# A change to a kernel

A Trainium2 kernel in raw Bass. Each change is traced through the code before it is run; then its result is given, and at the end why.

## The inputs

The reference program's inputs, by name, type and shape:

~~~text
x: float32 [8, 128, 256]
ctx_2048: float32 [8, 128, 256]
mask_Bx1x2048_fk1: float32 [8, 1, 256]
mask_BxS2_bk0: bool [8, 128]
L0_attn_Wq: float32 [256, 256]
L0_attn_bq: float32 [256]
L0_attn_Wk: float32 [256, 256]
L0_attn_bk: float32 [256]
L0_attn_Wv: float32 [256, 256]
L0_attn_bv: float32 [256]
L0_attn_Wo: float32 [256, 256]
L0_attn_bo: float32 [256]
L0_xattn_Wq: float32 [128, 128]
L0_xattn_bq: float32 [128]
L0_xattn_Wk: float32 [128, 128]
L0_xattn_bk: float32 [128]
L0_xattn_Wv: float32 [128, 128]
L0_xattn_bv: float32 [128]
L0_ffn_w_gate: float32 [1024, 256]
L0_ffn_w_up: float32 [1024, 256]
L0_ffn_w_down: float32 [256, 1024]
L1_attn_Wq: float32 [256, 256]
L1_attn_Wk: float32 [256, 256]
L1_attn_Wv: float32 [256, 256]
L1_attn_Wo: float32 [256, 256]
L1_attn_bo: float32 [256]
L1_xattn_wq: float32 [256, 256]
L1_xattn_bq: float32 [256]
L1_xattn_wkv: float32 [512, 256]
L1_xattn_bkv: float32 [512]
L1_xattn_wp: float32 [256, 256]
L1_xattn_bp: float32 [256]
L1_ffn_w_gate: float32 [1024, 256]
L1_ffn_w_up: float32 [1024, 256]
L1_ffn_w_down: float32 [256, 1024]
L2_attn_Wq: float32 [256, 256]
L2_attn_Wk: float32 [256, 256]
L2_attn_Wv: float32 [256, 256]
L2_attn_Wo: float32 [256, 256]
L2_ffn_Wg: float32 [8, 256]
L2_ffn_W1: float32 [896, 256]
L2_ffn_W2: float32 [256, 896]
L2_ffn_W3: float32 [896, 256]
L2_ffn_A1: float32 [8, 32, 256]
L2_ffn_B1: float32 [8, 896, 32]
L2_ffn_A2: float32 [8, 32, 896]
L2_ffn_B2: float32 [8, 256, 32]
L2_ffn_A3: float32 [8, 32, 256]
L2_ffn_B3: float32 [8, 896, 32]
L3_attn_Wq: float32 [256, 256]
L3_attn_Wkv: float32 [256, 128]
L3_attn_Wo: float32 [256, 256]
L3_attn_bo: float32 [256]
L3_xattn_ssm_kernel: float32 [16, 256]
L3_xattn_D: float32 [16]
L3_ffn_w1: float32 [682, 256]
L3_ffn_w3: float32 [682, 256]
L3_ffn_w2: float32 [256, 682]
~~~

## The kernel

This version passes the check below. Parts that the changes do not touch are left out, as marked.

~~~python
from contextlib import ExitStack
import concourse.bass as bass
from concourse import mybir
F32 = mybir.dt.float32
BF = mybir.dt.bfloat16
FR = mybir.dt.float32r
I32 = mybir.dt.int32
U32 = mybir.dt.uint32
U8 = mybir.dt.uint8
ALU = mybir.AluOpType
ACT = mybir.ActivationFunctionType
AX = mybir.AxisListType.X
B, S, D, H = 8, 128, 256, 16
MAGIC = 12582912.0
EXPONENT = 0x7F800000
Q_PARTS = (0, 1, 2, 0, 1, 0)
K_PARTS = (0, 0, 0, 1, 1, 2)
NSTAGE = 12
class Lane:
    def __init__(self, sem):
        self.sem, self.n, self.ops = sem, 0, []
    def __call__(self, f, *after, tick=True):
        if tick:
            self.n += 1
        self.ops.append((f, after, tick))
        return (self.sem, self.n) if tick else None
    def play(self, eng):
        seen = {}
        def wait(after):
            for t in after:
                if t is None:
                    continue
                if isinstance(t, list):
                    wait(t)
                elif seen.get(id(t[0]), 0) < t[1]:
                    seen[id(t[0])] = t[1]
                    eng.wait_ge(t[0], t[1])
        for f, after, tick in self.ops:
# ... lines 39 to 43 left out
    def __init__(self, bufs):
        self.bufs, self.free, self.at = bufs, [[] for _ in bufs], -1
    def take(self):
        self.at = (self.at + 1) % len(self.bufs)
        free, self.free[self.at] = self.free[self.at], None
        assert free is not None
        return self.at, self.bufs[self.at], free
    def done(self, i, *tokens):
        self.free[i] = list(tokens)
def build(nc, IN, OUT, stop=NSTAGE):
    ctx = ExitStack()
    with ctx:
        def sb(name, shape, dt=F32):
            return ctx.enter_context(nc.sbuf_tensor(name, shape, dt))
        def sem(name):
            return ctx.enter_context(nc.semaphore(name))
        V, A, PL, PE = (Lane(sem(n)) for n in ("s_vec", "s_act", "s_pool", "s_pe"))
        SP = Lane(None)
        loads = {}
        def dma(name, out, in_, *after):
            if name not in loads:
                loads[name] = [sem("d_" + name), 0]
            s = loads[name]
            s[1] += 16
            SP(lambda e: e.dma_start(out, in_).then_inc(s[0], 16), *after, tick=False)
            return (s[0], s[1])
        def mm(out, lhsT, rhs, start, stop, *after, tick=False):
            return PE(lambda e: e.matmul(out, lhsT, rhs, start=start, stop=stop, skip_group_check=True),
                      *after, tick=tick)
        def tr(out, in_, ident, *after, tick=False):
            return PE(lambda e: e.transpose(out, in_, ident), *after, tick=tick)
        psum = [ctx.enter_context(nc.psum_tensor(f"bank{i}", [128, 512], F32)) for i in range(8)]
# ... lines 76 to 118 left out
        def shared(suffix, kinds):
            with ExitStack() as c:
                return [c.enter_context(nc.sbuf_tensor(n + suffix, shape, dt)) for n, (shape, dt) in
                        zip(("oT", "QS", "KS", "wB"), kinds)]
        oT, QS, KS, wB = shared("", (([128, 2, B * S], F32), ([128, H, B * S], BF), ([128, H, B * S], BF),
                                     ([128, 8192], F32)))
        oTr, QSr, KSr, wBr = shared("r", (([128, 2, B * S], FR), ([128, 8192], FR), ([128, 8192], FR),
                                          ([128, 8192], FR)))
        G = KS[:, :, :].rearrange("p h t -> p (h t)").bitcast(F32)
        G2 = QS[:, :, :].rearrange("p h t -> p (h t)").bitcast(F32)
        ctok = oT[:, :, :].rearrange("p c t -> p (c t)").rearrange("p (b d) -> p b d", b=B)
        scr = {n: nc.dram_tensor(n, (3, 128 * 2048), BF, kind="Internal").ap() for n in ("scrq", "scrk")}
        scrm = nc.dram_tensor("scrm", (1, 2048), BF, kind="Internal").ap()
        scr["scrk4"] = nc.dram_tensor("scrk4", (3, 64 * 1024), BF, kind="Internal").ap()
# ... lines 133 to 138 left out
        def load(name, region, off, src, shape, *after):
            buf = {"A": wA, "B": wB}.get(region, region) if isinstance(region, str) else region
            n = 1
            for k in shape:
                n *= k
            dst = buf[:, off:off + n]
            if len(shape) == 2:
                dst = dst.rearrange("p (a b) -> p a b", a=shape[0])
                src = src.rearrange("(a p) b -> p a b", p=128)
            return dst, dma(name, dst, src, *after)
        W, later = {}, []
        def load_next():
            if later:
                key, f = later.pop(0)
                W[key] = f()
        t_mh = V(lambda e: e.memset(mhalf[:, :], -0.5))
        hfree = [[] for _ in range(4)]
        def layernorm(bs):
            return ln_scale(bs, ln_stats(bs))
        def ln_stats(bs):
            g0, g1 = bs[0], bs[-1] + 1
            for b in bs:
                t = V(lambda e, b=b: e.bn_stats(stats[:, b, :], x[:, b, :]), xt[b])
                t = V(lambda e, b=b: e.bn_aggr(mv[:, b, :], stats[:, b, :]), t)
            t = V(lambda e: e.tensor_scalar(ve[:, g0:g1], mv[:, g0:g1, 1], 1e-5, None, ALU.add), t)
            return PL(lambda e: e.tensor_tensor(rstd[:, g0:g1], ve[:, g0:g1], mhalf[:, g0:g1], ALU.pow), t, t_mh)
        def ln_scale(bs, t):
            th = {}
            for b in bs:
                th[b] = V(lambda e, b=b: e.tensor_scalar(
                    hr[:, b % 4, :], x[:, b, :], mv[:, b, 0:1], rstd[:, b:b + 1], ALU.subtract, ALU.mult),
                    t, hfree[b % 4])
            return th
        def to_features(src, th, dst, pairs, *after, ring=banks, off=0):
            out = {}
            for p in pairs:
                i, bk, fr = ring.take()
                for k, b in enumerate((2 * p, 2 * p + 1)):
                    for c in range(2):
                        tp = tr(bk[:, k * 256 + c * 128:k * 256 + c * 128 + 128],
                                src[:, b % 4, c * 128:c * 128 + 128], ident[:, :], fr, th[b], t_c0,
                                tick=(k + c == 2))
                    hfree[b % 4] = [tp]
                hfree[(2 * p) % 4] = [tp]
                t = A(lambda e, bk=bk, p=p: e.copy(
                    dst[:, :, p * 256 - off:p * 256 + 256 - off].rearrange("q c (b t) -> q b c t", b=2),
                    bk[:, :].rearrange("q (b c t) -> q b c t", b=2, c=2)), tp, *after)
                ring.done(i, t)
                out[2 * p] = out[2 * p + 1] = t
            return out
        lnt = {}
        def features(hf, dst, ring=banks, ahead=True):
            if hf == 0:
                lnt.clear()
                lnt.update(layernorm(range(0, 4)))
            elif not ahead:
                lnt.update(layernorm(range(4, 8)))
            tT = to_features(hr, lnt, dst, (2 * hf, 2 * hf + 1), ring=ring)
            if hf == 0 and ahead:
                lnt.update(layernorm(range(4, 8)))
            return tT
        ready, begun = {}, set()
        def pair_features(p):
            begun.add(p)
            t = ln_stats(range(2 * p, 2 * p + 2))
            yield
            th = ln_scale(range(2 * p, 2 * p + 2), t)
            yield
            ready.update(to_features(hr, th, hT, (p,)))
        def half_features(hf):
            todo = [[p for p in (2 * n, 2 * n + 1) if p not in begun] for n in range(2)]
            if hf == 0 and todo[0]:
                lnt.update(layernorm(range(2 * todo[0][0], 2 * todo[0][-1] + 2)))
            if todo[hf]:
                ready.update(to_features(hr, lnt, hT, todo[hf]))
            if hf == 0 and todo[1]:
                lnt.update(layernorm(range(2 * todo[1][0], 2 * todo[1][-1] + 2)))
            if hf == 1:
                begun.clear()
            return ready
        def add_bias(bc, th, t_b):
            for b in range(B):
                xt[b] = [PL(lambda e, b=b: e.tensor_tensor(x[:, b, :], x[:, b, :], bc[:, :], ALU.add), th[b], t_b)]
        def residual(p, i, bk, tp):
            t = V(lambda e: e.tensor_tensor(x[:, 2 * p:2 * p + 2, :], x[:, 2 * p:2 * p + 2, :],
                                            bk[:, :].rearrange("q (b d) -> q b d", b=2), ALU.add),
                  tp, xt[2 * p], xt[2 * p + 1])
            banks.done(i, t)
            xt[2 * p] = xt[2 * p + 1] = [t]
            return t
        def down(p, src, nk, w, t_src, t_w):
            i, bk, fr = banks.take()
            for k, b in enumerate((2 * p, 2 * p + 1)):
                for c in range(nk):
                    tp = mm(bk[:, k * 256:k * 256 + 256], src[:, c, b * S:b * S + S], w[:, c, :], c == 0,
                            c == nk - 1, fr, t_src, t_w, tick=(c == nk - 1 and k == 1))
            residual(p, i, bk, tp)
            return tp
# ... lines 237 to 266 left out
        def stack_read(*args):
            g = stack_steps(*args)
            while True:
                try:
                    next(g)
                except StopIteration as end:
                    return end.value
# ... lines 274 to 276 left out
        def advance():
            for g in list(active):
                try:
                    next(g)
                except StopIteration:
                    active.remove(g)
        def begin(head, steps, started=False):
            if not started:
                for _ in head(0):
                    pass
            active.append(head(1))
            for _ in range(steps):
                advance()
        def attention(bs, nt, kr, kc, mrow, kv, scale, t_stack, t_v, place, use, t_free, mask=None, maskT=None,
                      beside=None, ended=None):
            N = 128 * nt
# ... lines 293 to 297 left out
            def rows_unit(b, u):
# ... lines 299 to 310 left out
                for k in range(hpb):
                    h = g * hpb + k
                    tp = mm(bk[:, k * N:k * N + N], QS[0:kr, h, cq + tc * 128:cq + tc * 128 + 128],
                            KS[0:kr, kv(h), ck:ck + N], first, k == hpb - 1, fr, t_stack[b],
                            tick=(k == hpb - 1))
                    first = False
# ... lines 317 to 365 left out
            def cols_unit(b, u):
# ... lines 367 to 374 left out
                for k in range(hpb):
                    h = g * hpb + k
                    tp = mm(bk[:, k * N:k * N + N], KS[0:kc, kv(h), ck + s_ * 128:ck + s_ * 128 + 128],
                            QS[0:kc, h, cq:cq + N], first, k == hpb - 1, fr, t_stack[b], t_max[b],
                            tick=(k == hpb - 1))
                    first = False
# ... lines 381 to 390 left out
            def norm(b, jj, bi, ub, tpv):
                ui, ut, uf = Uring.take()
                t = A(lambda e: e.copy(ut[:, :], ub[:, :]), tpv, uf)
                ubanks.done(bi, t)
                yield
                i, bk, fr = banks.take()
                for q in range(4):
                    s_ = q * 128 if nt == 1 else (q % 2) * 256 + (q // 2) * 128
                    tp = tr(bk[:, q * 128:q * 128 + 128], ut[:, s_:s_ + 128], ident[:, :], fr, t, tick=(q == 3))
                Uring.done(ui, tp)
                yield from use(b, jj, i, bk, tp)
# ... lines 402 to 416 left out
        def heads16(b, i, bk, tp):
            s_ = b % 2
            v = bk[:, :].rearrange("p (h r) -> p h r", r=32)
            t = V(lambda e: e.reciprocal(rec[:, s_, :], v[:, :, 16]), tp, recfree[s_])
            t = V(lambda e: e.tensor_tensor(ot[:, s_, :].rearrange("p (h d) -> p h d", d=16), v[:, :, 0:16],
                                            rec[:, s_, :].unsqueeze(2).broadcast_to([128, 16, 16]), ALU.mult),
                  t, otfree[s_])
            recfree[s_] = t
            banks.done(i, t)
            return t
        def to_oT(b, t_o, *after):
            i, bk, fr = banks.take()
            for c in range(2):
                tp = tr(bk[:, c * 128:c * 128 + 128], ot[:, b % 2, c * 128:c * 128 + 128], ident[:, :], fr, t_o,
                        tick=(c == 1))
            otfree[b % 2] = [tp]
            t = A(lambda e: e.copy(oT[:, :, b * S:b * S + S], bk[:, 0:256].rearrange("p (c t) -> p c t", c=2)),
                  tp, *after)
            banks.done(i, t)
            return t
# ... lines 437 to 441 left out
            def _(e):
                SP.play(e)
                for s_, n in loads.values():
                    e.wait_ge(s_, n)
            @block.vector
            def _(e):
                V.play(e)
            @block.scalar
            def _(e):
                A.play(e)
            @block.gpsimd
            def _(e):
                PL.play(e)
            @block.tensor
            def _(e):
                PE.play(e)
# ... lines 458 to 481 left out
        K0 = scr["scrk"].rearrange("p (f t) -> f p t", t=2048)
        t_stack, t_v = {}, {}
        def l0x_kv(hf):
            t_k = []
            for p in (2 * hf, 2 * hf + 1):
                i, bk, fr = banks.take()
                tp = mm(bk[:, :], xwk, ctok[:, 2 * p:2 * p + 2, :], True, True, fr, t_xw, t_ctok, tick=True)
                t_k.append(split3(bk[:, :], bias[:, 7:8], K0[:, :, p * 512:p * 512 + 512], tp, i, t_bias)[0])
            for b in range(4 * hf, 4 * hf + 4):
                i, bk, fr = banks.take()
                for s_ in range(2):
                    tp = mm(bk[:, s_ * 128:s_ * 128 + 128], ctok[:, b, s_ * 128:s_ * 128 + 128], xwv, True, True, fr,
                            t_xw, t_ctok, tick=(s_ == 1))
                ri, rt, rf = Rring.take()
                t = V(lambda e, rt=rt, bk=bk: e.tensor_tensor(
                    rt[:, 0:256].rearrange("p (s o) -> p s o", s=2), bk[:, 0:256].rearrange("p (s o) -> p s o", s=2),
                    b2_bc[:, 0:128].unsqueeze(1).broadcast_to([128, 2, 128]), ALU.add), tp, rf, t_xw)
                banks.done(i, t)
                for s_ in range(2):
                    o = (b * 2 + s_) * 168
                    t2 = PL(lambda e, rt=rt, o=o, b=b, s_=s_: e.tensor_scalar(
                        vaug[:, o:o + 144].rearrange("p (h r) -> p h r", r=9)[:, :, 0:8],
                        rt[:, s_ * 128:s_ * 128 + 128].rearrange("p (h d) -> p h d", d=8),
                        smc[:, b * 2 + s_:b * 2 + s_ + 1], None, ALU.mult), t, t_va, t_sm0)
                Rring.done(ri, t2)
                t_v[b] = t2
            t_kk = stack_read(f"l0ks{hf}", KS, "scrk", K_PARTS, 8, H, hf * 1024, 1024, 2048, 64 * hf, t_k)
            return t_kk
        kvs = G2.rearrange("p (c t) -> p c t", t=B * S)
        th = {}
        t_ctxv = {}
        for hf in range(2):
            tT = features(hf, hT)
            th = lnt
            c0 = hf * 512
            for ec in range(2):
                zs = []
                for w in (wq, wk, wv):
                    i, bk, fr = banks.take()
                    for dc in range(2):
                        tp = mm(bk[:, :], w[:, dc, ec * 128:ec * 128 + 128], hT[:, dc, c0:c0 + 512], dc == 0, dc == 1,
                                fr, t_w0, tT[4 * hf], tT[4 * hf + 2], tick=(dc == 1))
                    zs.append((i, bk, tp))
                phi = []
                for n, (i, bk, tp) in enumerate(zs[:2]):
                    bcol = bias[:, 2 * n + ec:2 * n + ec + 1]
                    ri, rt, rf = Rring.take()
                    ei, eb, ef = Ering.take()
                    t0 = A(lambda e, eb=eb, bk=bk, bcol=bcol: e.activation(eb[:, :], bk[:, :], ACT.Exp, bias=bcol,
                                                                           scale=1.0), tp, ef, t_bias)
                    t1 = V(lambda e, rt=rt, bk=bk, bcol=bcol: e.tensor_scalar(rt[:, :], bk[:, :], bcol, 0.0, ALU.add,
                                                                              ALU.max), tp, t0, rf, t_bias)
                    banks.done(i, t0, t1)
                    t2 = V(lambda e, rt=rt, eb=eb: e.scalar_tensor_tensor(out=eb[:, :], in0=eb[:, :], scalar=1.0,
                                                                          in1=rt[:, :], op0=ALU.min, op1=ALU.add),
                           t0, t1)
                    Rring.done(ri, t2)
                    phi.append((ei, eb, t2))
                i, bk, tp = zs[2]
                ki, kb, kt = phi[1]
                bcol = bias[:, 4 + ec:5 + ec]
                t3 = V(lambda e, kb=kb, bk=bk, bcol=bcol: e.scalar_tensor_tensor(
                    out=kb[:, :], in0=bk[:, :], scalar=bcol, in1=kb[:, :], op0=ALU.add, op1=ALU.mult), tp, kt)
                banks.done(i, t3)
                ts = []
                for b in range(4 * hf, 4 * hf + 4):
                    ts.append(V(lambda e, b=b, kb=kb, ec=ec: e.tensor_tensor_scan(
                        kvs[:, ec, b * S:b * S + S], ones[:, :], kb[:, (b % 4) * S:(b % 4) * S + S], 0.0,
                        ALU.mult, ALU.add), t3, t_c0))
                Ering.done(ki, ts[-1])
                qi, qb, qt = phi[0]
                t4 = V(lambda e, qb=qb, ec=ec, c0=c0: e.scalar_tensor_tensor(
                    out=kvs[:, 2 + ec, c0:c0 + 512], in0=qb[:, :], scalar=0.25, in1=kvs[:, ec, c0:c0 + 512],
                    op0=ALU.mult, op1=ALU.mult), ts, qt)
                Ering.done(qi, t4)
                t_ctxv[hf] = t4
        add_bias(bo_bc, th, t_bo)
        t_kk = [l0x_kv(0), l0x_kv(1)]
        for p in range(4):
            t_l0 = down(p, kvs[:, 2:4, :], 2, wo, t_ctxv[p // 2], t_wo)
        if stop == 1:
            return finish()
        order = (0, 1, 4, 5, 2, 3, 6, 7)
        def qcol(b):
            return (2 * (b // 4) + b % 2) * 256
        t = V(lambda e: e.tensor_scalar(srow, wB[0:1, 6144:8192], 1.0, 4194304.0, ALU.subtract, ALU.mult), t_sm0, t_l0)
        t = dma("smrow", scrm[:, :], srow, t)
        dma("l0z", QS[49:116, :, 0:512], IN["c_zero"][:, :, 0:512].bitcast(BF).broadcast_to([67, H, 512]), t_l0)
        dma("l0z", QS[0:64, :, 512:1024], IN["c_zero"][:, :, 0:512].bitcast(BF).broadcast_to([64, H, 512]), t_l0)
        t_z = dma("l0z", QS[113:116, :, 512:1024], IN["c_zero"][:, :, 0:512].bitcast(BF).broadcast_to([3, H, 512]), t_l0)
        dma("l0e", KS[52:64, :, :], IN["c_zero"].bitcast(BF).broadcast_to([12, H, 1024]))
        for hf in range(2):
            r = 64 * hf + 48
            dma("l0e", KS[r:r + 1, :, :], scrm[0:1, hf * 1024:hf * 1024 + 1024].unsqueeze(1)
                .broadcast_to([1, H, 1024]), t)
            dma("l0e", QS[r:r + 1, :, hf * 512:hf * 512 + 512], IN["c_one3"][0:1, :, 0:512].bitcast(BF), t_l0)
            t_ext = dma("l0e", KS[r + 1:r + 4, :, :], IN["c_one3"].bitcast(BF))
        t_qs = {}
        def head_l0x(hf):
            th = layernorm(range(4 * hf, 4 * hf + 4))
            if hf == 1:
                yield
            for p in (2 * hf, 2 * hf + 1):
                i, bk, fr = banks.take()
                tp = mm(bk[:, :], xwq, hr[:, (2 * p) % 4:(2 * p) % 4 + 2, :], True, True, fr, t_xw, th[2 * p],
                        th[2 * p + 1], tick=True)
                hfree[(2 * p) % 4] = hfree[(2 * p + 1) % 4] = [tp]
                t_qs[2 * p] = t_qs[2 * p + 1] = split3(bk[:, :], bias[:, 6:7], Q0[:, :, p * 512:p * 512 + 512], tp, i,
                                                       t_bias, last=None if hf else V)[0]
                if p % 2 == 0:
                    for b in (2 * p, 2 * p + 1):
                        q_load(b, t_l0)
                yield
        def q_load(b, *after):
            r = 64 * (b // 4) + 49
            if b % 4 > 1:
                dma(f"l0q{b}", QS[r:r + 3, :, qcol(b):qcol(b) + 256], IN["c_zero"][:, :, 0:256].bitcast(BF).broadcast_to([3, H, 256]), *after)
            t = stack_read(f"l0q{b}", QS[:, :, qcol(b):], "scrq", Q_PARTS, 8, H, b * 256, 256, 2048, r - 49, t_qs[b],
                           *after)
            t_stack[b] = [t, t_kk[b // 4], t_ext, t_z]
        def q_next(b, tp):
            if b % 4 < 2:
                q_load(b + 2, tp)
        o8free = [[], []]
        l0x_bank = {}
        def use_l0x(b, jj, i, bk, tp):
            s_ = b % 2
            v = bk[:, :].rearrange("p (tc g r) -> p tc g r", tc=2, r=32)
            rv = rec[:, s_, :].rearrange("p (tc g) -> p tc g", tc=2)
            t = V(lambda e: e.reciprocal(rv, v[:, :, :, 8]), tp, recfree[s_])
            t = V(lambda e: e.tensor_tensor(rv, rv, smc[:, 2 * b:2 * b + 2].unsqueeze(2).broadcast_to([128, 2, 8]),
                                            ALU.mult), t)
            o = ot[:, s_, :].rearrange("p (tc j d) -> p tc j d", tc=2, d=8)[:, :, 8 * jj:8 * jj + 8, :]
            t = V(lambda e: e.tensor_tensor(o, v[:, :, :, 0:8], rv.unsqueeze(3).broadcast_to([128, 2, 8, 8]),
                                            ALU.mult), t, otfree[s_])
            recfree[s_] = t
            banks.done(i, t)
            if jj == 1:
                yield
                i2, bk2, fr2 = banks.take()
                for tc in range(2):
                    tp = tr(bk2[:, tc * 128:tc * 128 + 128], ot[:, s_, tc * 128:tc * 128 + 128], ident[:, :], fr2, t,
                            tick=(tc == 1))
                otfree[s_] = [tp]
                t = V(lambda e: e.tensor_tensor(x[:, b, :], x[:, b, :], bk2[:, 0:256], ALU.add), tp, xt[b])
                banks.done(i2, t)
                xt[b] = [t]
                if b % 2 == 1 and b // 2 in ():
                    active.append(pair_features(b // 2))
        begin(head_l0x, 1)
        attention(order, 2, 116, 116, 49, lambda h: h, 8 ** -0.5, t_stack, t_v,
                  lambda b: (64 * (b // 4), qcol(b), (b % 4) * 256), use_l0x, t_l0, ended=q_next)
        if stop == 2:
            return finish()
        def upper(out, in_, *after):
            return V(lambda e: e.tensor_copy(out, in_), *after)
        def lower(out, in_, up, *after):
            return V(lambda e: e.tensor_tensor(out, in_, up.bitcast(F32), ALU.subtract), *after)
        hlo = QSr[:, 6144:8192].rearrange("p (c t) -> p c t", c=2)
        def swiglu(ws, dn, nf, gbuf, t_free, prep=None, cols=None, beside=None):
            hhi = oTr
            tT = half_features(0)
            tg = {}
            def terms(a, b):
                return [(a[0], b[0])] + ([(a[0], b[1])] if b[1] is not None else []) + \
                    ([(a[1], b[0])] if a[1] is not None else [])
            def split_h(hf, tT):
                sl = slice(hf * 512, hf * 512 + 512)
                t = upper(hhi[:, :, sl], hT[:, :, sl], tT[4 * hf], tT[4 * hf + 2], t_free)
                return lower(hlo[:, :, sl], hT[:, :, sl], hhi[:, :, sl], t)
            def down2(p):
                hf = p // 2
                g, tgs = gbuf(hf), tg[hf]
                i, bk, fr = banks.take()
                for k, b in enumerate((2 * p, 2 * p + 1)):
                    n = 0
                    for c in range(nf):
                        todo = terms(g, dn)
                        for gp, dp in todo:
                            last = c == nf - 1 and (gp, dp) is todo[-1] or n == len(todo) * nf - 1
                            tp = mm(bk[:, k * 256:k * 256 + 256], gp[:, c, (b % 4) * S:(b % 4) * S + S], dp[:, c, :],
                                     n == 0, last, fr, tgs, dn[2], tick=(last and k == 1))
                            n += 1
                v = x[:, 2 * p:2 * p + 2, :]
                r = bk[:, :].rearrange("q (b d) -> q b d", b=2)
                if cols is None:
                    residual(p, i, bk, tp)
                else:
                    t = V(lambda e: e.scalar_tensor_tensor(out=v, in0=r, scalar=cols[2], in1=v, op0=ALU.mult,
                                                           op1=ALU.add), tp, xt[2 * p], xt[2 * p + 1], ws[0][2](0))
                    banks.done(i, t)
                    xt[2 * p] = xt[2 * p + 1] = [t]
                return tp
            if prep:
                prep(0)
                prep(1)
            t_d = None
            turn = 0 if gbuf(0) is gbuf(1) else 2
            for hf in range(2):
                if hf == 1:
                    tT = half_features(1)
                th = split_h(hf, tT)
                c0 = hf * 512
                ghi, glo = gbuf(hf)
                tg[hf] = []
                for f in range(nf):
                    if prep and hf == 0:
                        prep(f + 2)
                    bs_ = []
                    for w in ws:
                        i, bk, fr = banks.take()
                        n = 0
                        hp = (hhi, hlo)
                        for wi, hi_ in ((0, 0), (0, 1), (1, 0)):
                            if w[wi] is None:
                                continue
                            last = (wi == 1) or (w[1] is None and hi_ == 1)
                            for dc in range(2):
# ... lines 700 to 749 left out
        def l0_prep_all(n):
            if n < 8:
                l0_prep(n)
            if n == 7:
                t_dwp.extend([t_lo[8], t_lo[9]])
# ... lines 755 to 757 left out
        def project_split(hf, w, src, t_src, t_w, dst, bcols=None, sl=None, ring=banks):
# ... lines 759 to 786 left out
        def place16(b):
            return 0, b * S, b * S
        t_oT, after = {}, {}
        def use16(b, jj, i, bk, tp):
            t = heads16(b, i, bk, tp)
            yield
            t_oT[b] = to_oT(b, t)
            if b % 2 == 1:
                yield
                after["t"] = down(b // 2, oT, 2, after["w"], [t_oT[b - 1], t_oT[b]], after["t_w"])
                if b == 3 and after.get("next"):
                    active.append(after.pop("next")(0))
                if b // 2 in after.get("pairs", ()):
                    active.append(pair_features(b // 2))
# ... lines 801 to 806 left out
        def read_stacks():
            while reads:
                for _ in reads.pop(0):
                    pass
        def features_steps(hf, dst):
            th = layernorm(range(4 * hf, 4 * hf + 4))
            if hf == 0:
                lnt.clear()
            lnt.update(th)
            yield
            yield
            return to_features(hr, lnt, dst, (2 * hf, 2 * hf + 1))
        def head_l1(hf):
# ... lines 820 to 826 left out
            def read():
                t_qq = yield from stack_steps(f"l1qs{hf}", QS[:, :, hf * 512:], "scrq", Q_PARTS, 16, H, hf * 512, 512, 1024,
                                              0, t_q, t_l0f)
                t_kk = yield from stack_steps(f"l1ks{hf}", KS[:, :, hf * 512:], "scrk", K_PARTS, 16, H, hf * 512, 512, 1024,
                                              0, t_k, t_l0f)
                for b in range(4 * hf, 4 * hf + 4):
                    t_stack[b] = [t_qq, t_kk, t_ext]
            if hf == 0:
                reads.append(read())
# ... lines 836 to 858 left out
            def bc(ap):
                return ap.unsqueeze(2).broadcast_to([128, nb, 32])
# ... lines 861 to 886 left out
        def mx_weight(n, k):
            src = wB[:, 2048 * n + 512 * k:2048 * n + 512 * k + 512]
            out = src[:, 0:256].bitcast(BF)
            t, _ = mx_quant(mxw, src, 16, 1, 6.0, out, W[f"mw{n}"][1], t_va)
            mx_turns.append((n, k, out, t))
# ... lines 892 to 910 left out
        mx_work = [(n, k) for n in range(3) for k in range(4)]
        t_ext = dma("l1e", KS[96:99, :, :], IN["c_one3"].bitcast(BF), t_l0f)
        def mx_beside():
            if mx_turns:
                mx_turn(*mx_turns.pop(0))
            elif mx_work:
                mx_weight(*mx_work.pop(0))
# ... lines 918 to 932 left out
        def rowscale(amax, t):
            w = amax.shape[-1] // 2
            t = V(lambda e: e.tensor_scalar(amax[:, 0:w], amax[:, 0:w], 1.0 / 127.0, 1e-8, ALU.mult, ALU.max), t)
            return V(lambda e: e.reciprocal(amax[:, w:2 * w], amax[:, 0:w]), t)
# ... lines 937 to 990 left out
        def quant8(src, scol, t, out, t_free):
            t = V(lambda e: e.tensor_reduce(scol[:, 0:1], src, AX, ALU.max, apply_absolute_value=True), t, t_free)
            t = rowscale(scol, t)
            ri, rt, rf = Rring.take()
            t = V(lambda e: e.tensor_scalar(rt[:, 0:256], src, scol[:, 1:2], MAGIC, ALU.mult, ALU.add), t, rf)
            t = V(lambda e: e.tensor_scalar(out, rt[:, 0:256], MAGIC, None, ALU.subtract), t)
            Rring.done(ri, t)
            return t
        hqT = wA[:, 0:1024].bitcast(BF).rearrange("p (c t) -> p c t", c=2)
        scales = sc[:, 0, :]
        def qrow(b):
            o = 512 * (b // 4) + 256 * (b % 2)
            return hT[:, (b % 4) // 2, o:o + 256]
# ... lines 1004 to 1007 left out
        def head_l1x(hf):
# ... lines 1009 to 1056 left out
            def read():
                t_qq = yield from stack_steps(f"l1xqs{hf}", QS[:, :, hf * 512:], "scrq", Q_PARTS, 16, H, hf * 512, 512,
                                              1024, 0, t_q, t_l1a)
                t_kk = yield from stack_steps(f"l1xks{hf}", KS[:, :, hf * 512:], "scrk", K_PARTS, 16, H, hf * 512, 512,
                                              1024, 0, t_k, t_l1a)
                for b in bs:
                    t_stack[b] = [t_qq, t_kk, t_ext]
                yield from values(bs, cwv, cT, [t_ctxT, t_l1a], t_x1, add=b2_bc[:, :])
            if hf == 0:
# ... lines 1066 to 1068 left out
        after.update(w=ao, t_w=t_a1, next=head_l1x)
        read_stacks()
        begin(head_l1, 5, True)
        attention(range(B), 1, 96, 99, 96, lambda h: h, 0.25, t_stack, t_v, place16, use16, t_l0f, mask=cmask[:, 0, :],
                  maskT=cmask[:, 1, :], beside=l1_beside)
        while q8s or len(t_q8) < 2:
# ... lines 1075 to 1078 left out
        read_stacks()
        begin(head_l1x, 6, True)
        def use_l1x(b, jj, i, bk, tp):
            s_ = b % 2
# ... lines 1083 to 1106 left out
            xt[b] = [t]
        attention(range(B), 1, 96, 99, 96, lambda h: h, 0.25, t_stack, t_v, place16, use_l1x, t_l1a,
                  beside=lambda n: mx_beside())
        while mx_work or mx_turns:
# ... lines 1111 to 1149 left out
        def head_l2(hf):
# ... lines 1151 to 1155 left out
            def read():
                t_qq = yield from stack_steps(f"l2qs{hf}", QS[:, :, hf * 512:], "scrq", Q_PARTS, 16, H, hf * 512, 512,
                                              1024, 0, t_q, t_l1f)
                t_kk = yield from stack_steps(f"l2ks{hf}", KS[:, :, hf * 512:], "scrk", K_PARTS, 16, H, hf * 512, 512,
                                              1024, 0, t_k, t_l1f)
                for b in range(4 * hf, 4 * hf + 4):
                    t_stack[b] = [t_qq, t_kk, t_ext]
            if hf == 0:
                reads.append(read())
# ... lines 1165 to 1178 left out
        def mx_hq(b):
            qi, q8, qf = qh.take()
            t, tv = mx_quant(mxh, hr[:, b % 4, :], 8, 3, 7.5, q8, lnh[b], qf, t_l1x)
            hfree[b % 4] = [tv]
            hqs[b] = (qi, q8, t)
        def mx_hT(b):
            qi, q8, t = hqs.pop(b)
            i, bk, fr = ubanks.take()
            bb = bk[:, 0:128].bitcast(BF)
            for c in range(2):
                tp = tr(bb[:, c * 128:c * 128 + 128], q8[:, c * 128:c * 128 + 128], identb[:, :], fr, t, tick=(c == 1))
            qh.done(qi, tp)
            t = A(lambda e, b=b, bb=bb: e.copy(xqT[:, :, b * S:b * S + S], bb.rearrange("p (c t) -> p c t", c=2)), tp,
                  t_l1x)
            ubanks.done(i, t)
            hqs[b] = t
# ... lines 1195 to 1209 left out
        def mx_inter(b):
            ni, it, nf_ = inter.take()
            for hh, (ei, eb, t1, (i, bk, tp)) in enumerate(gates.pop(b)):
                t1 = V(lambda e, it=it, hh=hh, eb=eb, bk=bk: e.tensor_tensor(
                    it[:, hh * 512:hh * 512 + 512], eb[:, :], bk[:, :], ALU.mult), t1, tp, nf_, t_l1x)
                banks.done(i, t1)
                Ering.done(ei, t1)
            inters[b] = (ni, it, t1)
        def mx_round(b):
            ni, it, t1 = inters.pop(b)
            oi, ob, of = qout.take()
            t, tv = mx_quant(mxi, it, 32, 3, 7.5, ob[:, 0:1024], t1, of, t_l1x)
            inter.done(ni, tv)
            quants[b] = (oi, ob, t)
# ... lines 1224 to 1272 left out
        if stop == 6:
            return finish()
        t_ext = dma("l2e", KS[96:99, :, :], IN["c_one3"].bitcast(BF), t_l1f)
        read_stacks()
        later.append(("w1", lambda: load("l2m", "B", 0, IN["l2_w1"], [2, 896])))
# ... lines 1278 to 1286 left out
        after.update(w=ao, t_w=t_a2, pairs=())
        begin(head_l2, 6, True)
        attention(range(B), 1, 96, 99, 96, lambda h: h, 0.25, t_stack, t_v, place16, use16, t_l1f,
                  beside=lambda n: n > 1 and load_next())
        while later:
# ... lines 1292 to 1358 left out
        RW = [G2[:, 7168 + 512 * k:7680 + 512 * k] for k in range(2)]
        MK = [[vaug[:, 512 * (2 * k + c):512 * (2 * k + c) + 512] for c in range(2)] for k in range(2)]
        AM = [G[:, 7168 + 512 * c:7680 + 512 * c] for c in range(2)]
# ... lines 1362 to 1377 left out
            for b in bs:
                for c in range(2):
                    tp = mm(bk[:, (b % 4) * 8:(b % 4) * 8 + 8], hT[:, c, b * S:b * S + S], wg[:, c, :], c == 0, c == 1,
                            fr, ts, t_m2, tick=(c == 1 and b % 4 == 3))
            t = V(lambda e, bk=bk: e.tensor_copy(lg[:, :, :], bk[:, 0:32].rearrange("p (b e) -> p b e", e=8)), tp,
                  t_used)
            ring.done(i, t)
            tm = [V(lambda e, k=k: e.max(mx8[:, k, :], lg[:, k, :]), t) for k in range(4)]
            ti = [V(lambda e, k=k: e.max_index(ix8[:, k, :], mx8[:, k, :], lg[:, k, :]), tm) for k in range(4)]
            t = V(lambda e: e.tensor_copy(ixf[:, :, :], ix8[:, :, :]), ti)
            for k in range(2):
                t1 = V(lambda e, k=k: e.tensor_tensor(
                    oh[:, :, k, :], iota8[:, :].unsqueeze(1).broadcast_to([128, 4, 8]),
                    ixf[:, :, k:k + 1].broadcast_to([128, 4, 8]), ALU.is_equal), t, t_c1)
            t = V(lambda e: e.tensor_tensor(rw[:, :, 0:1], mx8[:, :, 1:2], mx8[:, :, 0:1], ALU.subtract), tm)
            t = A(lambda e: e.activation(rw[:, :, 1:2], rw[:, :, 0:1], ACT.Exp), t)
            t = V(lambda e: e.tensor_scalar(rw[:, :, 0:1], rw[:, :, 1:2], 1.0, None, ALU.add), t)
            t = V(lambda e: e.reciprocal(rw[:, :, 2:3], rw[:, :, 0:1]), t)
            t = V(lambda e: e.tensor_tensor(rw[:, :, 3:4], rw[:, :, 2:3], rw[:, :, 1:2], ALU.mult), t)
            for k in range(2):
                t = V(lambda e, k=k: e.tensor_tensor(rwo[:, :, k, :], oh[:, :, k, :],
                                                     rw[:, :, 2 + k:3 + k].broadcast_to([128, 4, 8]), ALU.mult), t, t1)
            yield
            i, bk, fr = ring.take()
            i2, bk2, fr2 = ring.take()
            for b in range(4):
                tp = tr(bk[0:16, b * 128:b * 128 + 128], oh[:, b, :, :].rearrange("p k e -> p (k e)"), ident[:, :], fr,
                        t1, tick=(b == 3))
            for b in range(4):
                tp2 = tr(bk2[0:16, b * 128:b * 128 + 128], rwo[:, b, :, :].rearrange("p k e -> p (k e)"), ident[:, :],
                         fr2, t, tick=(b == 3))
            t_oh = A(lambda e, bk=bk: e.copy(ohT[:, :], bk[0:16, :]), tp, t_used)
            ring.done(i, t_oh)
            t = A(lambda e, bk2=bk2: e.copy(rwT[0][:, :], bk2[0:16, :]), tp2, t_used)
            ri, rt, rf = Rring.take()
            t = V(lambda e, bk2=bk2, rt=rt: e.tensor_tensor(rt[0:16, :], bk2[0:16, :], rwT[0][:, :], ALU.subtract), t,
                  rf)
            ring.done(i2, t)
            t = V(lambda e, rt=rt: e.tensor_copy(rwT[1][:, :], rt[0:16, :]), t)
            t_rw = V(lambda e, rt=rt: e.tensor_tensor(rwT[2][:, :], rt[0:16, :], rwT[1][:, :], ALU.subtract), t)
            Rring.done(ri, t_rw)
            routed[hf] = (ts, t_oh, t_rw)
        for hf in range(2):
            for b in range(4 * hf, 4 * hf + 4):
                active.append(l2x(b, ready[b]))
                advance()
                if b == 0:
                    lnt.update(layernorm(range(4, 8)))
            if hf == 0:
                ready.update(features(1, hT))
                active.append(router(0))
        while active:
            advance()
        t_l2x = (PE.sem, PE.n)
        if stop == 8:
            return finish()
        cw3 = ctxT[:, :, :, :].rearrange("p c b t -> p (c b t)")
        hcT = cw3[:, 0:1024].rearrange("p (c t) -> p c t", c=2)
        oq, t_a3 = load("l3a", cw3, 1024, IN["l3_wq"], [2, 256], t_l2x)
        okk, t_a3 = load("l3a", cw3, 1536, IN["l3_wk"], [2, 64])
        ov, t_a3 = load("l3a", cw3, 1664, IN["l3_wv"], [2, 64])
        t_a3 = dma("l3a", bo_bc[:, :], IN["l3_bo"].partition_broadcast(128), t_l2x)
        th3 = {}
        K4 = scr["scrk4"].rearrange("p (f t) -> f p t", t=1024)
        def head_l3(hf):
            bs = range(4 * hf, 4 * hf + 4)
            ps = (2 * hf, 2 * hf + 1)
            ring = banks if hf else ubanks
            th = layernorm(bs)
            th3.update(th)
            yield
            yield
            tT = to_features(hr, th, hT, ps, ring=ring)
            ts = [tT[4 * hf], tT[4 * hf + 2]]
            if hf == 1:
                add_bias(bo_bc, th3, t_a3)
            yield
            tc_ = {}
            for b in bs:
                cw = sc[:, 0, 4 * b:4 * b + 4]
                t = V(lambda e, b=b, cw=cw: e.tensor_reduce(cw[:, 0:1], hr[:, b % 4, :], AX, ALU.add,
                                                            apply_absolute_value=True), th[b])
                t = A(lambda e, cw=cw: e.activation(cw[:, 1:2], cw[:, 0:1], ACT.Exp, scale=-1.0), t)
                t = V(lambda e, cw=cw: e.tensor_scalar(cw[:, 2:3], cw[:, 1:2], 1.0, None, ALU.add), t)
                t = V(lambda e, cw=cw: e.reciprocal(cw[:, 3:4], cw[:, 2:3]), t)
                tc_[b] = V(lambda e, b=b, cw=cw: e.tensor_scalar(hr[:, b % 4, :], hr[:, b % 4, :], cw[:, 3:4], None,
                                                                 ALU.mult), t, hfree[b % 4])
            yield
            yield
            tT2 = to_features(hr, tc_, hcT, ps, ring=ring, off=512 * hf)
            ts2 = [tT2[4 * hf], tT2[4 * hf + 2]]
            yield
            t_q = yield from project_split(hf, oq, hcT, ts2, t_a3, scrq, sl=slice(0, 512), ring=ring)
            i, bk, fr = ring.take()
            for dc in range(2):
                tp = mm(bk[0:64, :], okk[:, dc, :], hT[:, dc, hf * 512:hf * 512 + 512], dc == 0, dc == 1, fr, ts, t_a3,
                        tick=(dc == 1))
            pi, pt, pf = Pring.take()
            ri, rt, rf = Rring.take()
            t0 = A(lambda e, bk=bk: e.copy(pt[0:64, 0, :], bk[0:64, :]), tp, pf)
            t1 = V(lambda e, bk=bk: e.tensor_tensor(rt[0:64, :], bk[0:64, :], pt[0:64, 0, :], ALU.subtract), t0, rf)
            ring.done(i, t1)
            t2 = A(lambda e: e.copy(pt[0:64, 1, :], rt[0:64, :]), t1)
            t3 = PL(lambda e: e.tensor_tensor(pt[0:64, 2, :], rt[0:64, :], pt[0:64, 1, :], ALU.subtract), t2)
            t_k = dma(f"part{pi}", K4[:, :, hf * 512:hf * 512 + 512], pt[0:64, :, :], t3)
            Pring.done(pi, t_k)
            Rring.done(ri, t3)
            yield
            def read():
                t_qq = yield from stack_steps(f"l3qs{hf}", QS[:, :, hf * 512:], "scrq", Q_PARTS, 16, H, hf * 512, 512,
                                              1024, 0, t_q, t_l2m)
                t_kk = yield from stack_steps(f"l3ks{hf}", KS[:, :, hf * 512:], "scrk4", K_PARTS, 16, 4, hf * 512, 512,
                                              1024, 0, t_k, t_l2m)
                for b in bs:
                    i, bk, fr = banks.take()
                    for dc in range(2):
                        tp = mm(bk[:, 0:64], hT[:, dc, b * S:b * S + S], ov[:, dc, :], dc == 0, dc == 1, fr, ts, t_a3,
                                tick=(dc == 1))
                    for g in range(4):
                        o = vaug[:, b * 288:b * 288 + 272].rearrange("p (g r) -> p g r", g=4)[:, g, :]\
                            .rearrange("p (k r) -> p k r", r=17)[:, :, 0:16]
                        t = A(lambda e, o=o, bk=bk, g=g: e.copy(
                            o, bk[:, g * 16:g * 16 + 16].unsqueeze(1).broadcast_to([128, 4, 16])), tp, t_va)
                    banks.done(i, t)
                    t_v[b] = t
                    t_stack[b] = [t_qq, t_kk, t_al]
                    yield
            if hf == 0:
                reads.append(read())
            else:
                yield from read()
        for hf in range(2):
            bs = range(4 * hf, 4 * hf + 4)
            c0 = hf * 512
            while active:
                advance()
            ts, t_oh, t_rw = routed[hf]
            t_MK, t_RW = {}, {}
            for k in range(2):
                for c in range(2):
                    i, bk, fr = banks.take()
                    tp = mm(bk[:, :], rep[:, k, c * 128:c * 128 + 128], ohT[:, :], True, True, fr, t_oh, t_c1,
                            tick=True)
                    t_MK[k, c] = A(lambda e, k=k, c=c, bk=bk: e.copy(MK[k][c], bk[:, :]), tp, t_half, t_l2x)
                    banks.done(i, t_MK[k, c])
                i, bk, fr = banks.take()
                for n in range(3):
                    tp = mm(bk[:, :], rsel[:, k, :], rwT[n][:, :], n == 0, n == 2, fr, t_rw, t_c1, tick=(n == 2))
                t_RW[k] = A(lambda e, k=k, bk=bk: e.copy(RW[k], bk[:, :]), tp, t_half, t_l2x)
                banks.done(i, t_RW[k])
            t_rows[:] = [tp]
            am = {}
            for n, (w, dst) in enumerate(((a1, a1s), (a3, a3s))):
                for c in range(2):
                    i, bk, fr = banks.take()
                    for dc in range(2):
                        tp = mm(bk[:, :], w[:, dc, c * 128:c * 128 + 128], hT[:, dc, c0:c0 + 512], dc == 0, dc == 1,
# ... lines 1535 to 1549 left out
            def second(f, bs_):
                for (i, bk, wb, d0, d1, n) in bs_:
                    for c in range(2):
                        tp = mm(bk[:, :], wb[:, c, f * 128:f * 128 + 128], (d0, d1)[c], False, c == 1, am[n, c][1],
                                t_used[f], tick=(c == 1))
                gate(f, 1, X1, bs_, tp, True)
# ... lines 1556 to 1682 left out
        def add_D():
            h = len(t_T0)
            t_T0.append(V(lambda e: e.scalar_tensor_tensor(out=T0[:, h, 0:128], in0=anti, scalar=sml[:, h:h + 1],
                                                           in1=T0[:, h, 0:128], op0=ALU.mult, op1=ALU.add), W["t_T"][1]))
        after.update(w=ao, t_w=t_ao, pairs=(0,1,2,3))
        begin(head_l3, 5, True)
        attention(range(B), 1, 102, 105, 102, lambda h: h // 4, 0.25, t_stack, t_v, place16, use16, t_l2m, mask=wmask[:, :],
                  maskT=wmask[:, :], beside=tern_beside)
        while tern:
# ... lines 1692 to 1705 left out
        for hf in range(2):
# ... lines 1707 to 1752 left out
def _order(w, heads, d):
    import numpy as np
    return np.ascontiguousarray(w.reshape(heads, d, *w.shape[1:]).swapaxes(0, 1).reshape(w.shape))
def _bf(a):
    import numpy as np
    u = np.ascontiguousarray(a, dtype=np.float32).view(np.uint32).astype(np.uint64)
    return ((u + 0x7FFF + ((u >> 16) & 1)) >> 16).astype(np.uint16)
def _parts(a):
    import numpy as np
    a, rows = a.astype(np.float32), []
    for _ in range(3):
        rows.append(_bf(a))
        a = a - (rows[-1].astype(np.uint32) << 16).view(np.float32)
    return rows
def _constants():
# ... lines 1768 to 1788 left out
    c["c_iota"] = np.tile(np.arange(8, dtype=np.float32), (128, 1))
# ... lines 1790 to 1857 left out
def kernel(**inputs):
# ... lines 1859 to 1864 left out
    args = {n: nc.dram_tensor("in_" + n, a.shape, _mybir.dt.from_np(a.dtype), kind="ExternalInput").ap()
            for n, a in arrays.items()}
    out = nc.dram_tensor("out_x", (8, 128, 256), _mybir.dt.float32, kind="ExternalOutput").ap()
# ... lines 1868 to 1871 left out
~~~

## The check

Each version is built for the chip and then run in the instruction-level simulator with its race detector on. The run must end, and the outputs must be finite and agree with the reference within bounds. A version can fail by a data race, a semaphore race, a deadlock, NaN or inf, wrong values, a read of memory that it has not written, or a refusal by the build. The simulator fills memory that was never written with NaN and refuses most reads of bytes that still belong to an earlier tile.

## Change 1, to the kernel above

~~~diff
--- before.py
+++ after.py
@@ -556,7 +556,7 @@
                 Ering.done(qi, t4)
                 t_ctxv[hf] = t4
         add_bias(bo_bc, th, t_bo)
-        t_kk = [l0x_kv(0), l0x_kv(1)]
+        t_kk = [l0x_kv(0)]
         for p in range(4):
             t_l0 = down(p, kvs[:, 2:4, :], 2, wo, t_ctxv[p // 2], t_wo)
         if stop == 1:
@@ -628,7 +628,10 @@
                 xt[b] = [t]
                 if b % 2 == 1 and b // 2 in ():
                     active.append(pair_features(b // 2))
-        begin(head_l0x, 1)
+        for _ in head_l0x(0):
+            pass
+        t_kk.append(l0x_kv(1))
+        begin(head_l0x, 1, True)
         attention(order, 2, 116, 116, 49, lambda h: h, 8 ** -0.5, t_stack, t_v,
                   lambda b: (64 * (b // 4), qcol(b), (b % 4) * 256), use_l0x, t_l0, ended=q_next)
         if stop == 2:
@@ -1443,10 +1446,11 @@
             bs = range(4 * hf, 4 * hf + 4)
             ps = (2 * hf, 2 * hf + 1)
             ring = banks if hf else ubanks
+            rest = (2, 2) if hf else (3, 2)
             th = layernorm(bs)
             th3.update(th)
-            yield
-            yield
+            for _ in range(rest[0]):
+                yield
             tT = to_features(hr, th, hT, ps, ring=ring)
             ts = [tT[4 * hf], tT[4 * hf + 2]]
             if hf == 1:
@@ -1462,8 +1466,8 @@
                 t = V(lambda e, cw=cw: e.reciprocal(cw[:, 3:4], cw[:, 2:3]), t)
                 tc_[b] = V(lambda e, b=b, cw=cw: e.tensor_scalar(hr[:, b % 4, :], hr[:, b % 4, :], cw[:, 3:4], None,
                                                                  ALU.mult), t, hfree[b % 4])
-            yield
-            yield
+            for _ in range(rest[1]):
+                yield
             tT2 = to_features(hr, tc_, hcT, ps, ring=ring, off=512 * hf)
             ts2 = [tT2[4 * hf], tT2[4 * hf + 2]]
             yield
~~~

### Trace

1. The diff, hunk by hunk.
 - Hunk 1: `t_kk` starts with `l0x_kv(0)` only. The four `down` calls over `kvs` therefore come before the second K/V half.
 - Hunk 2: `begin(head_l0x, 1)` is unrolled. `head_l0x(0)` runs to its end, `t_kk.append(l0x_kv(1))` follows, then `begin(head_l0x, 1, True)`. It touches `banks`, `Rring`, `vaug`, DRAM `scrk`, `KS` partitions from 64, and semaphore `d_l0ks1`.
 - Hunks 3 and 4: in `head_l3`, `rest` is (3, 2) for half 0 and (2, 2) for half 1. Half 0 gains one yield before the first `to_features`; the second pause stays at two. It touches `hr`, `hT`, `hcT` and `ubanks` only in emission time.

2. Is `t_kk[1]` read before it exists? The reader is `t_stack[b] = [t, t_kk[b // 4], t_ext, t_z]` in `q_load`.
 - In `head_l0x(0)`, p runs over 0 and 1. Only p=0 passes `p % 2 == 0`, so `q_load` runs for b=0 and b=1, index 0.
 - The append comes next.
 - `begin(..., 1, True)` skips the `head(0)` loop, appends `head_l0x(1)` and advances once. That emits `layernorm(range(4, 8))` and stops at `if hf == 1: yield`.
 - At p=2 it calls `q_load` for 4 and 5, index 1, which now exists. `q_next` maps 0→2, 1→3, 4→6 and 5→7. The list then has two members, so the index closes.

3. Are `t_v[4]` to `t_v[7]` and the V half there in time? `l0x_kv(1)` iterates b=4..7, each with s_=0 and 1. For b=4 the offsets are 1344 and 1512; for b=7 they are 2352 and 2520. `t_v[b] = t2` is set before `attention(...)` receives the dictionary. The second Pool token has the higher count on the Pool lane, as before. No slot offset changed.

4. Can the K stack meet the DMAs now queued ahead of it?
 - K_PARTS has six entries, and 6·8 = 48 rows, so the call with base `64 * hf` = 64 names rows 64..111. The body of `stack_steps` is left out.
 - `l0e` writes rows 52..63, and per half `r` = 48 or 112 and `r + 1:r + 4` = 49..51 or 113..115. These are disjoint from 64..111.
 - The read consumes `scrk` columns 1024..2047 and carries `t_k`, the tokens of p=2 and p=3 from `split3`. The Trainium skill's DMA page says a DMA that reads what another wrote needs the first one's completion semaphore; `t_k` is passed for that.
 - Q parts go to the `scrq` tensor, so the reversed order of Q half 0 and K half 1 shares no DRAM bytes.

5. Could a fixed semaphore count now be met by other increments? `d_l0ks1` is its own name, with one owner. Part semaphores are bound to Pring slots, and the printed `head_l3` pattern has `Pring.done(pi, t_k)` free the slot only by the DMA token. `split3` is left out, so its own done line is not visible. `l0z` and `l0e` receive the same DMAs in the same relative order, with tokens taken at their last calls. No printed wait changes its meaning.

6. The main loss: `t_l0` used to come after every PE read by `l0x_kv(1)`. It now comes before them. Which writers rely on `t_l0`, and do they hit `ctok`, `xwk`, `xwv`, `vaug` or `KS`?
 - The `l0z` DMAs write `QS`. `QS` aliases `G2`, hence `kvs`, whose last readers are the `down` matmuls ending in `t_l0`. `l0x_kv` reads `ctok`, which is `oT`, so `QS` is not its source.
 - `q_load(b, t_l0)` writes `QS` again; same closure.
 - `attention(..., t_l0)` passes it as `t_free`; the use is in left-out lines.
 - `srow` is written by Vector after `t_sm0, t_l0`. The placement of `srow` is left out, so whether it shares bytes with `ctok` or the moved weights cannot be shown. The printed lines show no overlap. This remains a residual risk, not a finding.

7. Does anything printed overwrite `oT` before the late matmuls? `use_l0x` transposes `ot` and adds into `x`; it never calls `to_oT`. The first printed later write is `upper(hhi[:, :, sl], ...)` in `swiglu`, with `hhi = oTr`. It waits `tT`, which comes from Scalar copies waiting on transposes issued after `l0x_kv(1)`. The Trainium skill's PSUM page states that matmuls complete in program order, and a transpose is a matmul there. That orders the `ctok` reads before this write.

8. Do rings or lanes lock? `head_l0x(0)` is exhausted before the insertion, so no generator holds a slot across it. In `l0x_kv` the V part takes and releases `banks` and `Rring` each trip; the K part passes slot i to `split3`, whose release is left out but whose call form is unchanged. All tokens handed to new positions were created earlier in emission order, so the moved operations add no backward wait. Bank reuse carries `fr`, so PE does not write a bank still being evacuated.

9. `x` and `hr`: `l0x_kv(1)` touches neither. `head_l0x(0)` normalises `x` after `xt[b]` from `residual`, and `add_bias` and all four `down` calls precede it. The values are unchanged.

10. The longer pause in `head_l3(0)`. `layernorm(bs)` fills `hr[0..3]`, then three yields pass before the transposes read them. Could another LayerNorm overwrite `hr` in that gap?
 - `head_l3(1)` is appended by `begin(head_l3, 5, True)`, meant to follow the end of half 0. The append of half 0 and its drain are in left-out lines, so neither a fixed advance count nor a full drain can be read there.
 - The printed pattern elsewhere is `while active: advance()`, which tolerates another yield. No printed LayerNorm falls in the gap.
 - `hT` half 0 is written by a Scalar copy after `tp`. A later transpose stands behind at least as many PE reads of the old half, so delay does not weaken that order.
 - Half 1 keeps two and two yields, exactly its previous schedule.

11. Correction to the breadth of step 10: `ubanks` take and done both sit inside one `to_features` call, so the extra yield holds no ubank. Only `hr` stays occupied longer. `tc_` is created after the transposes and still waits `hfree[b % 4]`, set by `hfree[b % 4] = [tp]`.

12. Weighing. No printed line gives a certain failure. The riskiest new accesses are the late reads of `ctok`, `xwk` and `xwv` after `t_l0`. The `QS` writers are closed by `kvs = G2...`, the `oT` writer by the PE-ordered token chain. The unseen home of `srow` and the unseen driver of `head_l3(0)` leave some doubt: a race from the first, or a missing stack token from the second. The forecast is a pass.

Verdict before the run: it passes the check (chance of passing: 80 in 100).

### Result

The version read memory that it had not written, or went out of bounds.

~~~text
RuntimeError: Attempt to read data for sbuf tensor KS (id: 57) accessed memory that's partially uninitialized
~~~

## Trying a fix

The message names a read of `KS` whose bytes are partly unwritten; it gives no line or rows, and id 57 only labels the tensor. `attention` gets 116 for `kr` and `kc`, so every scores matmul reads `KS[0:116]`. Rows 64..111 come from `l0ks1`, even for b=0, where zeros in `QS` cancel them. `t_stack[0]` holds only `t_kk[0]`, which covers rows 0..47. Formerly `l0ks1` was queued before `l0z`, `l0e` and the Q loads. `t_kk.append(l0x_kv(1))` queues it behind Q loads 0 and 1, so b=0 can start before it lands. One repair is to make b=0 wait for both halves. `q_load(0)` runs before the append, so `t_kk[1]` cannot be indexed there; the list itself can be stored, since `wait` walks lists in `play`.

~~~diff
--- before.py
+++ after.py
@@ -599,5 +599,5 @@
             t = stack_read(f"l0q{b}", QS[:, :, qcol(b):], "scrq", Q_PARTS, 8, H, b * 256, 256, 2048, r - 49, t_qs[b],
                            *after)
-            t_stack[b] = [t, t_kk[b // 4], t_ext, t_z]
+            t_stack[b] = [t, t_kk, t_ext, t_z]
         def q_next(b, tp):
             if b % 4 < 2:
~~~

By the time the lanes are played, `t_kk` holds both tokens, so the first scores matmul waits for rows 0..47 and 64..111. No deadlock should follow: the matmuls feeding `l0ks1` precede attention on PE, and the Q loads ahead of it on SP wait for none of attention. No space or count changes. The unseen home of `srow` and left-out uses of `t_stack` leave some risk of a second fault. A pass is likely. Chance of passing: 87 in 100.

The patched version passed the check.

The run confirms that the wait on both K halves is enough for the check; it was not run on a chip. The patch cures the fault and keeps all four hunks. It gives up only the chance that the first scores matmuls overlap the second K load, which they read. "`t_stack[0]` holds only `t_kk[0]`" is true of the K halves alone: `t`, `t_ext` and `t_z` are there too. The rows given to `l0ks1` rest on the left-out `stack_steps`. No other printed place needs the mend.

## Why change 1 failed

A matmul reads every partition of its operands, those that meet zeros included, so its wait must cover every load into them. This rule comes from the code, and the run bears it out. Before the change `t_stack[0]` did not name the second K half either, but `l0ks1` was queued ahead of the `l0z`, `l0e` and Q loads that b=0 waits for. The Trainium skill's DMA page says that completion is not FIFO per issuing engine. A chip has the same missing wait: finite leftovers times zero vanish, but NaN or inf bits would spoil the scores (not run).

The trace in hindsight. Step 2 is true in what it says but asked too little. It quoted `t_stack[b] = [t, t_kk[b // 4], t_ext, t_z]` and ended with "so the index closes". It asked only whether the list entry existed, not whether a batch of half 0 needs only half 0 of K.

Step 4 then computed rows 64..111 correctly but compared writers with writers. No step set those rows against the printed reader `KS[0:kr, kv(h), ck:ck + N]`.

Step 5's "No printed wait changes its meaning" is misleading: the wait on the b=0 Q load had implied that the K half 1 loads were already issued, and it lost that.

Step 12 ranked the late reads of `ctok`, `xwk` and `xwv` as riskiest, which missed the place, and its forecast of a pass was wrong. Those late reads stay in the patched version, as do the `head_l3` pauses, and the check passes with them; the home of `srow` is still left out.

To carry over. When loads into a stacked operand are moved later, list every partition the matmul contracts over, including those multiplied by zero rows, and match each to a token it waits for. A wait on a later-issued DMA does not show that an earlier one has landed on SDMA engines that the later one does not use.
